# A change to a kernel

A Trainium2 kernel in raw Bass. Each change is traced through the code before it is run; then its result is given, and at the end why.

## The inputs

From the reference program:

~~~python
kernel_name = 'mk_flamingo_gated_d1_seqx_r8_9b323c'
~~~

The reference program's inputs, by name, type and shape:

~~~text
x: float32 [32, 64, 128]
ctx_1024: float32 [32, 64, 128]
mask_BxS2_bk0: bool [32, 64]
g_xattn: float32 [1]
g_ffn: float32 [1]
L0_xattn_g1: float32 [128]
L0_xattn_b1: float32 [128]
L0_xattn_g2: float32 [128]
L0_xattn_b2: float32 [128]
L0_xattn_Wq: float32 [128, 1024]
L0_xattn_Wkv: float32 [128, 2048]
L0_xattn_Wout: float32 [1024, 128]
L0_ffn_gate_w: float32 [8, 128]
L0_ffn_wi_gate: float32 [8, 512, 128]
L0_ffn_wi_up: float32 [8, 512, 128]
L0_ffn_wo: float32 [8, 128, 512]
~~~

## The kernel

This version passes the check below. Parts that the changes do not touch are left out, as marked.

~~~python
from contextlib import ExitStack
import concourse.bass as bass
from concourse import mybir
F32 = mybir.dt.float32
F32R = mybir.dt.float32r
BF16 = mybir.dt.bfloat16
U32 = mybir.dt.uint32
I32 = mybir.dt.int32
U8 = mybir.dt.uint8
ALU = mybir.AluOpType
ACT = mybir.ActivationFunctionType
AX_X = mybir.AxisListType.X
P = 128
B, S, D = 32, 64, 128
HEADS, DH = 16, 64
EPS = 1e-5
E, F = 8, 512
TOP_K = 2
N = B * S
CAP = max(int(N / E * 1.25), 1)
ROWS = TOP_K * CAP
SLOTS = E * ROWS
SCALE = 1.0 / float(DH) ** 0.5
MASKED = 1e30
GB = 4
NG = B // GB
HALVES = 2 * GB
PAIRS = 4
GT = GB * S
TC = GT // P
ROW = D + 1
EMPTY = float(1 << 22)
FC = F // P
SC = ROWS // P
NT = N // P
HEADS_OF_SLOT = {2: (0, 3), 3: (3, 6), 4: (6, 9), 5: (9, 12), 6: (12, 14), 7: (14, 16)}
assert ROWS % P == 0 and CAP <= 512 and NG % 2 == 0
def flamingo_block(nc, x, ctx_in, mask, g_xattn, g_ffn, g1, b1, g2, b2, Wq, Wkv, Wout,
                   gate_w, wi_gate, wi_up, wo, out):
    with ExitStack() as ctx:
        def sb(name, shape, dt=F32, scope=ctx):
            return scope.enter_context(nc.sbuf_tensor(name, shape, dt))
        def bank(name):
            return ctx.enter_context(nc.psum_tensor(name, [P, 512], F32))
        def sem(name):
            return ctx.enter_context(nc.semaphore(name))
# ... lines 47 to 49 left out
        y_tokens = nc.dram_tensor("y_tokens", (TOP_K * N, D), F32).ap()
        x1_tokens = nc.dram_tensor("x1_tokens", (N, D), F32).ap()
        ident = sb("ident", [P, P])
        before = sb("before", [P, P], BF16)
# ... lines 54 to 56 left out
        token_i = sb("token_i", [P, NT], I32)
        token_f = sb("token_f", [P, NT])
# ... lines 59 to 61 left out
        var_scale = sb("var_scale", [P, 1])
        var_eps = sb("var_eps", [P, 1])
        gate_t = sb("gate_t", [P, E])
        affine = sb("affine", [P, 2, D])
        gains = sb("gains", [P, 2])
        tanhs = sb("tanhs", [P, 2])
        A = sb("A", [P, 2, HEADS, D], F32R)
        Bw = sb("Bw", [P, 2, HEADS, D], F32R)
        tok = sb("tok", [P, 2, GB, D])
        X = sb("X", [P, 2, 2, GB, D], F32R)
        XT = sb("XT", [P, 2, 2, GB, P], F32R)
# ... lines 73 to 77 left out
        mask_g = sb("mask_g", [1, 2, GB, S], BF16)
# ... lines 79 to 84 left out
        x1 = sb("x1", [P, 2, TC, D])
# ... lines 86 to 109 left out
        wts_all = sb("wts_all", [P, NT, TOP_K])
        row_i = sb("row_i", [P, 2, SC], U32)
        with ExitStack() as first:
            wq_sb = sb("wq_sb", [P, HEADS * DH], F32, first)
            wkv_sb = sb("wkv_sb", [P, 2 * HEADS * DH], F32, first)
            wout_sb = sb("wout_sb", [P, HEADS // 2, D], F32, first)
            gate_sb = sb("gate_sb", [E, D], F32, first)
            w_t = sb("w_t", [P, 3 * HEADS // 2, P], F32, first)
            empty = sb("empty", [P, SC, ROW], F32, first)
        with ExitStack() as second:
            px = sb("px", [P, 2, 2, GB, HEADS, S], F32R, second)
            q = sb("q", [P, 2, 2, GB, HEADS, S], F32R, second)
        with ExitStack() as third:
            hid = sb("hid", [P, TOP_K, 2, FC, CAP], F32R, third)
            hid_full = sb("hid_full", [P, 4, CAP], F32, third)
            yet = sb("yet", [P, ROWS], F32, third)
            ye = sb("ye", [P, 2, SC, D], F32, third)
            silu = sb("silu", [P, 2, CAP], F32, third)
            xe_t = sb("xe_t", [P, 2, 2, SC * P], F32R, third)
            xe = sb("xe", [P, 2, SC, ROW], F32, third)
            ewt = sb("ewt", [P, 2, 3, 2, FC, P], F32R, third)
            ew = sb("ew", [P, 2, 3, FC, P], F32, third)
            x1_all = sb("x1_all", [P, NT, D], F32, third)
# ... lines 133 to 138 stand in the diff
        px_bank = bank("pxb")
        q_bank = [bank("q0"), bank("q1")]
# ... lines 141 to 147 stand in the diff
        const_step, consts = sem("const_step"), sem("consts")
        gate_copied, tanh_done = sem("gate_copied"), sem("tanh_done")
        wt_done, wt_copied = sem("wt_done"), sem("wt_copied")
        ab_done, ab_hi, ab_lo = sem("ab_done"), sem("ab_hi"), sem("ab_lo")
        gate_done = sem("gate_done")
        stats_step, rstd_step = sem("stats_step"), sem("rstd_step")
        normed_done, scaled_done, tok_done = sem("normed_done"), sem("scaled_done"), sem("tok_done")
        X_hi, X_lo = sem("X_hi"), sem("X_lo")
        xt_done, xt_hi, xt_lo = sem("xt_done"), sem("xt_hi"), sem("xt_lo")
        q_done, q_hi, q_lo = sem("q_done"), sem("q_hi"), sem("q_lo")
        mask_ready = sem("mask_ready")
        s_done, max_done, exp_done = sem("s_done"), sem("max_done"), sem("exp_done")
        recip_done, norm_done = sem("recip_done"), sem("norm_done")
        tr_done, tr_hi, tr_lo = sem("tr_done"), sem("tr_hi"), sem("tr_lo")
        px_done, px_hi, px_lo = sem("px_done"), sem("px_hi"), sem("px_lo")
        y_done, y_copied, yt_done = sem("y_done"), sem("y_copied"), sem("yt_done")
        x1_done, t_stats_step, t_rstd_step = sem("x1_done"), sem("t_stats_step"), sem("t_rstd_step")
        xn_done, xnt_done, xnt_copied = sem("xn_done"), sem("xnt_done"), sem("xnt_copied")
        logits_done, route_step, place_step = sem("logits_done"), sem("route_step"), sem("place_step")
        gap_done, ratio_done, wts_done = sem("gap_done"), sem("ratio_done"), sem("wts_done")
        onehot_done, pos_done, counts_step = sem("onehot_done"), sem("pos_done"), sem("counts_step")
        slot_done = sem("slot_done")
        x1_stored, in_x1, wts_kept = [sem("x1_stored0"), sem("x1_stored1")], sem("in_x1"), sem("wts_kept")
        scattered, xn_free = [sem("scattered0"), sem("scattered1")], sem("xn_free")
        in_ew = [sem("in_ew0"), sem("in_ew1")]
        in_xe = [sem("in_xe0"), sem("in_xe1")]
        turned, turned_hi, turned_lo, rows_done = sem("turned"), sem("turned_hi"), sem("turned_lo"), sem("rows_done")
        gu_done, silu_done, hid_done = sem("gu_done"), sem("silu_done"), sem("hid_done")
        hid_hi, hid_lo = sem("hid_hi"), [sem("hid_lo_first"), sem("hid_lo_second")]
# ... lines 177 to 183 stand in the diff
            body(0, 0, False, False, True, True)
            body(1, 1, True, False, True, True)
            with eng.Fori(1, NG // 2 - 1) as it:
                body(it * 2, 0, True, True, True, True)
                body(it * 2 + 1, 1, True, True, True, True)
            body(NG - 2, 0, True, True, False, True)
            body(NG - 1, 1, True, True, False, False)
        def experts(eng, body):
            body(0, 0, 1)
            body(1, 1, 2)
# ... lines 194 to 200 left out
        TURN_BANK = (tr_bank, r_bank, tr_bank, r_bank, tr_bank)
        BACK_BANK = (r_bank, tr_bank)
        Y_BANK = (px_bank, y_bank)
# ... lines 204 to 207 left out
        def turned_into(part, p, j):
            if j < 3:
                return flat(ewt[:, p, j, part])
            return xe_t[:, p, part, 0:512] if j == 3 else xe_t[:, p, part, 512:ROWS]
        def turn_bank(e, j):
            if isinstance(e, int) and e == 0:
                return (sc_bank[0], sc_bank[1], q_bank[0], r_bank, tr_bank)[j]
            return TURN_BANK[j]
        LAST = NG * HALVES
        block = ctx.enter_context(nc.Block())
        @block.sync
        def _(sp):
            def load_tok(n, p):
                sp.dma_start(tok[0:S, p], ctx_in[n * GB:(n + 1) * GB].rearrange("b s d -> s b d")).then_inc(in_tok[p], 16)
                sp.dma_start(tok[S:P, p], x[n * GB:(n + 1) * GB].rearrange("b s d -> s b d")).then_inc(in_tok[p], 16)
                sp.dma_start(mask_u8[:, p], mask[n * GB:(n + 1) * GB].rearrange("b s -> (b s)").unsqueeze(0)
                             ).then_inc(in_tok[p], 16)
# ... lines 225 to 233 stand in the diff
            load_resid(1, 1)
            sp.wait_ge(empty_ready, 2)
            for e in range(E):
                sp.dma_start(x_slots[e * ROWS:(e + 1) * ROWS, :].rearrange("(c p) d -> p c d", p=P),
                             empty[:]).then_inc(slots_empty, 16)
            for c in range(TOP_K * NT // 4):
                sp.dma_start(y_tokens[c * 512:(c + 1) * 512, :].rearrange("(c p) d -> p c d", p=P),
                             empty[:, 0:4, 0:D]).then_inc(slots_empty, 16)
            for n in range(2, 5):
                sp.wait_ge(xt_done, n - 1)
                sp.wait_ge(X_lo, n - 1)
                sp.wait_ge(mask_ready, n - 1)
                load_tok(n, n % 2)
            def store_x1(n, p):
                sp.wait_ge(x1_done, n + 1)
                sp.dma_start(x1_tokens[n * GT:(n + 1) * GT, :].rearrange("(c p) d -> p c d", p=P), x1[:, p]
                             ).then_inc(x1_stored[p], 16)
            for n in range(2, NG):
                p = n % 2
                store_x1(n - 2, p)
                if n + 3 < NG:
                    sp.wait_ge(xt_done, n + 2)
                    sp.wait_ge(X_lo, n + 2)
                    sp.wait_ge(mask_ready, n + 2)
                    load_tok(n + 3, 1 - p)
                sp.wait_ge(x1_stored[p], n // 2 * 16)
                sp.wait_ge(xn_done, (n - 1) * (TC + 1))
                load_resid(n, p)
                sp.wait_ge(scattered[p], n // 2 * 16 * TC * TOP_K)
                sp.sem_inc(xn_free, 1)
            def load_expert(e, p):
                for j, w in enumerate((wi_gate, wi_up)):
                    sp.dma_start(ew[:, p, j], w[bass.ds(e, 1)].rearrange("o (c p) d -> p (o c) d", p=P)
                                 ).then_inc(in_ew[p], 16)
                sp.dma_start(ew[:, p, 2], wo[bass.ds(e, 1)].rearrange("o d (c f) -> d (o c) f", c=FC)
                             ).then_inc(in_ew[p], 16)
            def load_inputs(e, p):
                sp.dma_start(xe[:, p], x_slots[bass.ds(e * ROWS, ROWS), :].rearrange("(c p) d -> p c d", p=P)
                             ).then_inc(in_xe[p], 16)
            sp.wait_ge(s_done, LAST)
# ... lines 274 to 277 left out
            for p in range(2):
                sp.wait_ge(scattered[p], 16 * TOP_K * NT // 2)
            load_inputs(0, 0)
            load_inputs(1, 1)
            for p in range(2):
                sp.wait_ge(x1_stored[p], NG // 2 * 16)
            sp.dma_start(x1_all[:], x1_tokens.rearrange("(c p) d -> p c d", p=P)).then_inc(in_x1, 16)
            def next_expert(e, p):
                sp.wait_ge(turned, e * TURNS + TURNS)
                load_expert(e + 2, p)
                sp.wait_ge(rows_done, e + 1)
                load_inputs(e + 2, p)
            with sp.Fori(0, E // 2 - 1) as it:
                next_expert(it * 2, 0)
                next_expert(it * 2 + 1, 1)
            sp.wait_ge(y_sent, 16 * SC * E)
            for r in range(4):
                for k in range(TOP_K):
                    row = k * N + r * 512
# ... lines 297 to 303 stand in the diff
        @block.gpsimd
        def _(pool):
            count = [0]
            def const(ins):
                ins.then_inc(const_step, 1)
                count[0] += 1
            for s in (wts_kept, counts_step, y_copied):
                pool.sem_inc(s, 1)
            pool.sem_inc(xn_free, 2)
            const(pool.memset(ident[:], 0.0))
            const(pool.memset(before[:], 0.0))
            pool.wait_ge(const_step, 2)
            const(pool.affine_select(out=ident[:], in_=ident[:], compare_op=ALU.not_equal, fill=1.0, base=0,
# ... lines 317 to 326 stand in the diff
            const(pool.iota(iota_i[:], [[1, E]], base=0, channel_multiplier=0))
            const(pool.iota(token_i[:], [[P, NT]], base=0, channel_multiplier=1))
# ... lines 329 to 339 stand in the diff
            pool.wait_ge(const_step, count[0])
            const(pool.tensor_copy(token_f[:], token_i[:]))
            const(pool.tensor_copy(iota_e[:], iota_i[:]))
            pool.wait_ge(const_step, count[0])
            pool.sem_inc(consts, 1)
            def ln_rstd(n):
                pool.wait_ge(stats_step, n * 2 * GB + 2 * GB)
                apart(pool)
                pool.tensor_scalar(var_adj[:], moments[:, :, 1], var_scale[:, 0:1], var_eps[:, 0:1],
                                   ALU.mult, ALU.add).then_inc(rstd_step, 1)
                pool.wait_ge(rstd_step, n * 2 + 1)
                pool.tensor_tensor(rstd[:], var_adj[:], minus_half[:], ALU.pow).then_inc(rstd_step, 1)
            def ln_gain(n, p):
                pool.wait_ge(normed_done, n + 1)
                pool.tensor_tensor(tok[:, p], tok[:, p], affine[:, 0:1, :].broadcast_to((P, GB, D)),
                                   ALU.mult).then_inc(scaled_done, 1)
            def ln_shift(n, p):
                pool.wait_ge(scaled_done, n + 1)
                pool.tensor_tensor(tok[:, p], tok[:, p], affine[:, 1:2, :].broadcast_to((P, GB, D)),
                                   ALU.add).then_inc(tok_done, 1)
            def split_tok(n, p):
                pool.wait_ge(X_hi, n + 1)
                pool.tensor_tensor(X[:, p, 1], tok[:, p], X[:, p, 0].bitcast(F32), ALU.subtract).then_inc(X_lo, 1)
            ln_rstd(0)
# ... lines 364 to 376 stand in the diff
                                   rsums[:, i % 2].unsqueeze(2).broadcast_to((P, PAIRS, P)), ALU.mult
                                   ).then_inc(norm_done, 1)
            def token_rstd(n):
                pool.wait_ge(t_stats_step, n * 2 * TC + 2 * TC)
                apart(pool)
                pool.tensor_scalar(t_var[:], t_moments[:, :, 1], EPS, None, ALU.add).then_inc(t_rstd_step, 1)
                pool.wait_ge(t_rstd_step, n * 2 + 1)
                pool.tensor_tensor(t_rstd[:], t_var[:], minus_half[:, 0:TC], ALU.pow).then_inc(t_rstd_step, 1)
            def number_tokens(n, p):
                pool.wait_ge(xn_free, n + 1)
                apart(pool)
                pool.tensor_copy(xn[:, p, :, D], token_f[:, bass.ds(n * TC, TC)]).then_inc(xn_done, 1)
            def count_tokens(n):
                pool.wait_ge(pos_done, n + 1)
                for c in range(TC):
                    pool.tensor_tensor(counts[:], counts[:], onehot[:, TOP_K * c:TOP_K * (c + 1), :].rearrange(
                        "p k e -> p (k e)"), ALU.add).then_inc(counts_step, 1)
# ... lines 394 to 396 left out
                pool.tensor_copy(wts_all[:, bass.ds(n * TC, TC), :], wts_g[:]).then_inc(wts_kept, 1)
# ... lines 398 to 406 left out
            pool.wait_ge(slots_empty, 16 * (E + TOP_K * NT // 4))
            def group(g, p, y, tail, ln, more):
                for i in range(HALVES):
# ... lines 410 to 413 left out
                    if ln and i == 1:
                        ln_rstd(g + 2)
                    if more and i == 2:
                        split_tok(g + 1, 1 - p)
                    if ln and i == 3:
                        ln_gain(g + 2, p)
                    if ln and i == 4:
                        ln_shift(g + 2, p)
# ... lines 422 to 450 left out
                        pool.wait_ge(y_sent, (e - 1) * 16 * SC)
                    pool.sem_inc(ye_free, 1)
                for f in range(FC):
                    hidden_rest(e, f)
                if not first:
                    rows_copied(e - 1)
                    for c in range(SC):
                        send_rows(e - 1, 1 - p, c)
            experts(pool, expert)
            pool.wait_ge(y_sent, (E - 1) * 16 * SC)
# ... lines 461 to 474 stand in the diff
                act.wait_ge(xt_done, n + 1)
                act.copy(flat(XT[:, p, 0]), src[:]).then_inc(xt_hi, 1)
            def X_round(n, p):
                if not (isinstance(n, int) and n < 2):
# ... lines 479 to 501 stand in the diff
                if not early:
                    act.wait_ge(tr_done, u - 1)
                for j in range(PAIRS):
                    act.activation(probs[:, r, j], sc_bank[r][:, j * P:(j + 1) * P], ACT.Exp,
                                   bias=neg_max[:, r, j:j + 1], accum_out=sums[:, r, j:j + 1]
                                   ).then_inc(exp_done, 1)
            def probs_round(v, i, early):
                act.wait_ge(tr_done, v + 1)
                if not early:
                    act.wait_ge(px_done, v - 1)
# ... lines 512 to 516 left out
            def copy_y(n):
                act.wait_ge(y_done, n + 1)
                act.copy(flat(yt[:]), y_bank[:, 0:GT]).then_inc(y_copied, 1)
            def copy_xnt(n):
                act.wait_ge(xnt_done, n + 1)
                act.copy(flat(xn_t[:]), r_bank[:, 0:GT]).then_inc(xnt_copied, 1)
# ... lines 523 to 525 left out
            act.wait_ge(slots_empty, 16 * (E + TOP_K * NT // 4))
            def group(g, p, y, tail, ln, more):
                start = isinstance(g, int) and g == 0
                for i in range(HALVES):
                    u = g * HALVES + i
                    softmax(u, i, start and i < 2)
                    if ln and i == 7:
                        xt_round(g + 2, p, r_bank)
                    if more:
                        q_round(g + 1, 1 - p, i)
                    if more and i == 1:
                        X_round(g + 1, 1 - p)
# ... lines 538 to 551 left out
            def turn_round(e, p, j):
                act.wait_ge(turned, e * TURNS + j + 1)
                dst = turned_into(0, p, j)
                act.copy(dst, turn_bank(e, j)[:, 0:dst.shape[1]]).then_inc(turned_hi, 1)
# ... lines 556 to 576 left out
                    if not (first and u == 0):
                        if u == 0:
                            hid_round(e - 1, UNITS - 1)
                        else:
                            hid_round(e, u - 1)
                    if u == 2 and not first:
                        copy_yet(e - 1, 1)
                    if u == 6:
                        copy_yet(e, 0)
                    if number is not None and u in TURN_AFTER:
                        turn_round(e + 1, 1 - p, TURN_AFTER[u])
# ... lines 588 to 602 stand in the diff
                    mm = pe.transpose(setup_banks[k][:, j * P:(j + 1) * P], src, ident[:])
                mm.then_inc(wt_done, 1)
            def transpose_tok(n, p, dst):
                pe.wait_ge(tok_done, n + 1)
# ... lines 607 to 620 stand in the diff
                    if k < 4:
# ... lines 622 to 628 stand in the diff
                    pe.wait_ge(q_lo, n * 8 + k - 1)
                for h in (2 * k, 2 * k + 1):
# ... lines 631 to 642 stand in the diff
                    pe.wait_ge(mask_ready, g + 1)
                if i < 2:
                    pe.wait_ge(q_lo, g * 8 + 4 * i + 4)
                if not early:
                    pe.wait_ge(exp_done, (u - 1) * PAIRS)
                s = sc_bank[i % 2][:].rearrange("p (j k) -> p j k", j=PAIRS)
                pe.matmul(s[:, :, 0:S], ones[0:1, :], mask_g[:, p, b:b + 1].broadcast_to((1, PAIRS, S)),
                          start=True, stop=False, skip_group_check=True)
                for j in range(PAIRS):
                    h = 2 * (PAIRS * hf + j)
                    mm = product(s[:, j], lambda a: flat(q[:, p, a, b, h:h + 2]), lambda c: XT[:, p, c, b], P,
                                 start=False, stop=j == PAIRS - 1, skip_group_check=True)
                mm.then_inc(s_done, 1)
            def transpose_probs(v, i, early):
# ... lines 657 to 659 left out
                for j in range(PAIRS):
                    mm = pe.transpose(tr_bank[:, j * P:(j + 1) * P], probs[:, i % 2, j], ident[:])
                mm.then_inc(tr_done, 1)
# ... lines 663 to 671 left out
            def out_heads(n, p, h0, h1):
                if h0 == 0:
                    pe.wait_ge(px_lo, n * HALVES + HALVES)
                    pe.wait_ge(y_copied, n + 1)
                for h in range(h0, h1):
                    mm = product(y_bank[:, 0:GT], lambda a: Bw[:, a, h], lambda b: px[:, p, b, :, h], GT,
                                 start=h == 0, stop=h == HEADS - 1)
                if h1 == HEADS:
                    mm.then_inc(y_done, 1)
            def transpose_y(n):
                pe.wait_ge(y_copied, n + 2)
                for c in range(TC):
                    mm = pe.transpose(r_bank[:, c * P:(c + 1) * P], yt[:, c], ident[:])
                mm.then_inc(yt_done, 1)
            def transpose_xn(n, p):
                pe.wait_ge(xn_done, n * (TC + 1) + TC + 1)
                for c in range(TC):
                    mm = pe.transpose(r_bank[:, c * P:(c + 1) * P], xn[:, p, c, 0:D], ident[:])
                mm.then_inc(xnt_done, 1)
            def route_logits(n):
                pe.wait_ge(xnt_copied, n + 1)
                for c in range(TC):
                    mm = pe.matmul(r_bank[:, c * E:(c + 1) * E], xn_t[:, c], gate_t[:], start=True, stop=True)
                mm.then_inc(logits_done, 1)
            def positions(n):
                pe.wait_ge(onehot_done, n + 1)
                pe.wait_ge(counts_step, n * TC + 1)
                for c in range(TC):
                    o = r_bank[:, 64 + c * TOP_K * E:64 + (c + 1) * TOP_K * E]
# ... lines 701 to 704 left out
                    mm = pe.matmul(o, ones[:], counts[:], start=False, stop=True)
                mm.then_inc(pos_done, 1)
            def group(g, p, y, tail, ln, more):
                start = isinstance(g, int) and g == 0
                for i in range(HALVES):
# ... lines 710 to 712 left out
                    if ln and i == 7:
                        if tail:
                            pe.wait_ge(slot_done, g - 1)
                        transpose_tok(g + 2, p, r_bank)
                    if more:
                        if i == 0:
                            pe.wait_ge(xt_lo, g + 2)
                        project(g + 1, 1 - p, i)
# ... lines 721 to 743 left out
            out_heads(NG - 1, 1, 0, HEADS)
            positions(NG - 2)
            def turn(e, p, j, number):
# ... lines 747 to 757 left out
                chunks = (ew[:, p, j, c] for c in range(FC)) if j < 3 else (
                    xe[:, p, c, 0:D] for c in range((j - 3) * 4, min(SC, (j - 2) * 4)))
                for c, chunk in enumerate(chunks):
                    mm = pe.transpose(turn_bank(e, j)[:, c * P:(c + 1) * P], chunk, ident[:])
                mm.then_inc(turned, 1)
# ... lines 763 to 773 left out
            def gate_up(e, p, u):
# ... lines 775 to 777 left out
                for j, b in enumerate((sc_bank[u % 2], q_bank[u % 2])):
                    mm = product(b[:, 0:CAP], lambda a: ewt[:, p, j, a, f],
                                 lambda c: xe_t[:, p, c, k * CAP:(k + 1) * CAP], CAP)
                mm.then_inc(gu_done, 1)
            def down(e, p, k, f):
# ... lines 783 to 785 left out
                mm = product(Y_BANK[k][:, 0:CAP], lambda a: ewt[:, p, 2, a, f], lambda b: hid[:, k, b, f], CAP,
                             start=f == 0, stop=f == FC - 1)
                if f == FC - 1:
                    mm.then_inc(yet_done, 1)
            def turn_back(e, piece, last=False):
# ... lines 791 to 794 left out
                for c in range(4 * piece, min(SC, 4 * piece + 4)):
                    mm = pe.transpose(BACK_BANK[piece][:, c % 4 * P:(c % 4 + 1) * P], yet[:, c * P:(c + 1) * P],
                                      ident[:])
                mm.then_inc(ye_done, 1)
# ... lines 799 to 817 left out
        def _(dve):
            def ln_stats(n, p, loads):
                dve.wait_ge(in_tok[p], loads * 48)
                for b in range(GB):
                    dve.bn_stats(stats[:, b], tok[:, p, b]).then_inc(stats_step, 1)
                dve.wait_ge(stats_step, n * 2 * GB + GB)
                if not isinstance(n, int):
                    apart(dve)
                for b in range(GB):
                    dve.bn_aggr(moments[:, b], stats[:, b]).then_inc(stats_step, 1)
            def ln_normalise(n, p):
                dve.wait_ge(rstd_step, n * 2 + 2)
                for b in range(GB):
                    ins = dve.tensor_scalar(tok[:, p, b], tok[:, p, b], moments[:, b, 0:1], rstd[:, b:b + 1],
                                            ALU.subtract, ALU.mult)
                ins.then_inc(normed_done, 1)
            def rest(out_lo, full, hi, wait_for, value, done, scale=None):
                dve.wait_ge(wait_for, value)
                if scale is None:
                    dve.tensor_tensor(out_lo, full, hi.bitcast(F32), ALU.subtract).then_inc(done, 1)
                else:
                    dve.scalar_tensor_tensor(out_lo, full, scale, hi.bitcast(F32), ALU.mult, ALU.subtract
                                             ).then_inc(done, 1)
            def xt_rest(n, p, src):
                rest(flat(XT[:, p, 1]), src[:], flat(XT[:, p, 0]), xt_hi, n + 1, xt_lo)
# ... lines 843 to 862 stand in the diff
                    ins = dve.tensor_tensor(q[:, p, 1, :, h, :],
                                            q_bank[k % 2][:, (h % 2) * GT:(h % 2 + 1) * GT].rearrange(
# ... lines 865 to 872 stand in the diff
                    dve.wait_ge(norm_done, u - 1)
                dve.tensor_reduce(neg_max[:, i % 2], sc_bank[i % 2][:].rearrange("p (j k) -> p j k", j=PAIRS),
                                  AX_X, ALU.max, negate=True).then_inc(max_done, 1)
            def row_recip(u, i):
                dve.wait_ge(exp_done, (u + 1) * PAIRS)
                dve.reciprocal(rsums[:, i % 2], sums[:, i % 2]).then_inc(recip_done, 1)
            def px_rest(v, p, i):
                b, hf = divmod(i, 2)
                rest(flat(px[:, p, 1, b, 8 * hf:8 * hf + 8]), px_bank[:], flat(px[:, p, 0, b, 8 * hf:8 * hf + 8]),
                     px_hi, v + 1, px_lo)
            def probs_rest(v, i):
                rest(probs_t[:, i % 2, 1], tr_bank[:], probs_t[:, i % 2, 0], tr_hi, v + 1, tr_lo)
            def residual(n, p, nh):
                dve.wait_ge(yt_done, n + 1)
                dve.wait_ge(in_resid[p], nh * 16 + 16)
                dve.scalar_tensor_tensor(flat(x1[:, p]), r_bank[:, 0:GT], tanhs[:, 0:1], flat(x1[:, p]),
                                         ALU.mult, ALU.add).then_inc(x1_done, 1)
# ... lines 890 to 896 left out
            def token_norm(n, p):
                dve.wait_ge(t_rstd_step, n * 2 + 2)
                dve.wait_ge(xn_free, n + 1)
                for c in range(TC):
                    dve.tensor_scalar(xn[:, p, c, 0:D], x1[:, p, c], t_moments[:, c, 0:1], t_rstd[:, c:c + 1],
                                      ALU.subtract, ALU.mult).then_inc(xn_done, 1)
            ROUTE = 6
            def route(n):
# ... lines 905 to 911 left out
                step(dve.tensor_copy(flat(logits[:]), r_bank[:, 0:TC * E]))
# ... lines 913 to 923 left out
            def place(n, p):
# ... lines 925 to 932 left out
                step(dve.tensor_tensor(placed[:], r_bank[:, 64:64 + TC * TOP_K * E].rearrange(
                         "p (c e) -> p c e", e=E), onehot[:], ALU.mult),
                     dve.tensor_scalar(ratio1[:], ratio[:], 1.0, None, ALU.add),
                     dve.scalar_tensor_tensor(base[:], choice[:], float(ROWS), k_offset[:], ALU.mult, ALU.add))
                step(dve.tensor_reduce(pos[:], placed[:], AX_X, ALU.add),
                     dve.reciprocal(wts[:, :, 0], ratio1[:]))
                step(dve.tensor_tensor(base_k[:], base[:], pos[:], ALU.add),
                     dve.tensor_scalar(valid[:], pos[:], float(CAP), None, ALU.is_lt),
                     dve.tensor_tensor(wts[:, :, 1], ratio[:], wts[:, :, 0], ALU.mult))
                step(dve.scalar_tensor_tensor(moved[:], base_k[:], float(-SLOTS), valid[:], ALU.add, ALU.mult))
                dve.tensor_scalar(slot[:, p], moved[:], float(SLOTS), None, ALU.add).then_inc(slot_done, 1)
                dve.wait_ge(wts_kept, n + 1)
                dve.tensor_scalar(wts_g[:], wts[:], tanhs[:, 1:2], None, ALU.mult).then_inc(wts_done, 1)
                assert done[0] == PLACE
            dve.wait_ge(tanh_done, 1)
            dve.wait_ge(consts, 1)
            half = [None]
            def group(g, p, y, tail, ln, more):
                start = isinstance(g, int) and g == 0
                gh = g // 2 if isinstance(g, int) else half[0]
                for i in range(HALVES):
                    u = g * HALVES + i
                    row_recip(u, i)
                    if ln and i == 7:
                        xt_rest(g + 2, p, r_bank)
                    if more:
                        q_rest(g + 1, 1 - p, i)
# ... lines 960 to 969 left out
                    if ln and i == 1:
                        ln_stats(g + 2, p, gh + 2)
                    if more and i == 3:
                        group_mask(g + 1, 1 - p)
                    if tail and i == 3:
                        route(g - 2)
                    if ln and i == 2:
                        ln_normalise(g + 2, p)
# ... lines 978 to 995 left out
            def turn_rest(e, p, j):
                dst, hi = turned_into(1, p, j), turned_into(0, p, j)
                rest(dst, turn_bank(e, j)[:, 0:dst.shape[1]], hi, turned_hi, e * TURNS + j + 1, turned_lo)
# ... lines 999 to 1007 left out
            def hidden_rest(e, f):
                rest(hid[:, 1, 1, f], hid_full[:, f], hid[:, 1, 0, f], hid_hi, e * UNITS + FC + f + 1, hid_lo[1])
            def copy_rows(e, p, piece):
                dve.wait_ge(ye_done, e * 2 + piece + 1)
                dst = flat(ye[:, p, 4 * piece:min(SC, 4 * piece + 4)])
                dve.tensor_copy(dst, BACK_BANK[piece][:, 0:dst.shape[1]]).then_inc(ye_copied, 1)
            def expert(e, p, number):
                first = isinstance(e, int) and e == 0
                for u in range(UNITS):
# ... lines 1017 to 1019 left out
                    dve.tensor_tensor(hid_full[:, u % 4], silu[:, u % 2], q_bank[u % 2][:, 0:CAP], ALU.mult
# ... lines 1021 to 1032 left out
                    dve.wait_ge(ye_free, e)
                dve.tensor_tensor(row_i[:, p], xe[:, p, :, D], row_offset[:], ALU.add).then_inc(rows_done, 1)
            experts(dve, expert)
            hidden_rest(E - 1, FC - 1)
            dve.wait_ge(ye_free, E - 1)
            copy_rows(E - 1, 1, 0)
            copy_rows(E - 1, 1, 1)
            dve.wait_ge(in_x1, 16)
            dve.wait_ge(wts_kept, NG + 1)
            for r in range(4):
                dve.wait_ge(picked[r], 16 * TOP_K)
# ... lines 1044 to 1053 stand in the diff
_OUT = ((32, 64, 128), 'float32')
def kernel(**inputs):
    import numpy as _np
    import concourse.bacc as _bacc
    from concourse import mybir as _mybir
    from concourse.bass_utils import run_bass_kernel_spmd as _run
    nc = _bacc.Bacc("TRN2", target_bir_lowering=False, num_devices=1)
    arrays, args = {}, []
    for name in _INS:
        a = _np.ascontiguousarray(inputs[name])
        arrays[f"in_{name}_dram"] = a
# ... lines 1065 to 1069 left out
~~~

## The check

Each version is built for the chip and then run in the instruction-level simulator with its race detector on. The run must end, and the outputs must be finite and agree with the reference within bounds. A version can fail by a data race, a semaphore race, a deadlock, NaN or inf, wrong values, a read of memory that it has not written, or a refusal by the build. The simulator fills memory that was never written with NaN and refuses most reads of bytes that still belong to an earlier tile. The race detector takes semaphore waits and drains, with what follows from them, as order. Queue order serves between TensorE's matmuls and transposes, except in the row-tile case below; on another engine it does not order a compute instruction's write after an earlier compute instruction's read, whatever the distance. It also counts as data races, when nothing orders them, two engines on one PSUM bank and 32-partition quadrant, reads included; two matmuls from different row tiles of one tiling mode into one bank and quadrant; and two Pool instructions in which different Q7 cores both read or both write the same 16 partitions, the cores being counted from each operand's start partition. A wait on an engine's compute instruction covers its earlier compute instructions. Most reads of SBUF or PSUM bytes last written under another tensor's name are refused, padding included.

## Change 1, to the kernel above

~~~diff
--- before.py
+++ after.py
@@ -133,6 +133,7 @@
         with ExitStack() as fourth:
             y_pick = sb("y_pick", [P, TOP_K, NT, D], F32, fourth)
             part = sb("part", [P, NT, D], F32, fourth)
+            scaled = sb("scaled", [P, NT, D], F32, fourth)
             final = sb("final", [P, NT, D], F32, fourth)
         sc_bank = [bank("sc0"), bank("sc1")]
         tr_bank = bank("tr")
@@ -141,7 +142,10 @@
         y_bank = bank("yb")
         r_bank = bank("rb")
         setup_banks = [sc_bank[0], sc_bank[1], tr_bank, px_bank, q_bank[0], q_bank[1]]
-        in_qkv, in_wout, in_affine, in_small = sem("in_qkv"), sem("in_wout"), sem("in_affine"), sem("in_small")
+        SETUP_ORDER = (("queries", 0), ("queries", 1), ("output weights", 4), ("output weights", 5),
+                       ("queries", 2), ("queries", 3), ("output weights", 6), ("output weights", 7),
+                       ("queries", 4), ("queries", 5), ("queries", 6), ("queries", 7))
+        in_q, in_k, in_v, in_wout, in_affine, in_small = sem("in_q"), sem("in_k"), sem("in_v"), sem("in_wout"), sem("in_affine"), sem("in_small")
         in_tok = [sem("in_tok0"), sem("in_tok1")]
         in_resid = [sem("in_resid0"), sem("in_resid1")]
         empty_ready, slots_empty = sem("empty_ready"), sem("slots_empty")
@@ -177,7 +181,7 @@
         yet_done, yet_copied, ye_done, ye_copied, ye_free, y_sent = sem("yet_done"), sem("yet_copied"), sem("ye_done"), sem("ye_copied"), sem("ye_free"), sem("y_sent")
         waits_met = sem("waits_met")
         picked = [sem(f"picked{r}") for r in range(4)]
-        part_done, final_done, stored = sem("part_done"), sem("final_done"), sem("stored")
+        part_done, scaled2_done, final_done, stored = sem("part_done"), sem("scaled2_done"), sem("final_done"), sem("stored")
         def apart(eng):
             eng.sem_inc(waits_met, 1)
         def schedule(eng, body):
@@ -225,9 +229,10 @@
             def load_resid(n, p):
                 sp.dma_start(x1[:, p], x_flat[n * GT:(n + 1) * GT, :].rearrange("(c p) d -> p c d", p=P)
                              ).then_inc(in_resid[p], 16)
-            sp.dma_start(wq_sb[:], Wq).then_inc(in_qkv, 16)
+            sp.dma_start(wq_sb[:], Wq).then_inc(in_q, 16)
             load_tok(0, 0)
-            sp.dma_start(wkv_sb[:], Wkv).then_inc(in_qkv, 16)
+            sp.dma_start(wkv_sb[:, 0:HEADS * DH], Wkv[:, 0:HEADS * DH]).then_inc(in_k, 16)
+            sp.dma_start(wkv_sb[:, HEADS * DH:], Wkv[:, HEADS * DH:]).then_inc(in_v, 16)
             sp.dma_start(wout_sb[:], Wout.rearrange("(c p) e -> p c e", p=P)).then_inc(in_wout, 16)
             load_tok(1, 1)
             load_resid(0, 0)
@@ -297,7 +302,7 @@
                     sp.dma_start(y_pick[:, k, 4 * r:4 * r + 4], y_tokens[row:row + 512, :].rearrange(
                         "(c p) d -> p c d", p=P)).then_inc(picked[r], 16)
             for r in range(4):
-                sp.wait_ge(final_done, 4 * r + 4)
+                sp.wait_ge(final_done, r + 1)
                 sp.dma_start(out_flat[r * 512:(r + 1) * 512, :].rearrange("(c p) d -> p c d", p=P),
                              final[:, 4 * r:4 * r + 4]).then_inc(stored, 16)
             sp.wait_ge(stored, 64)
@@ -317,10 +322,12 @@
                                      pattern=[[-1, P]], channel_multiplier=1))
             const(pool.affine_select(out=before[:], in_=before[:], compare_op=ALU.is_ge, fill=1.0, base=0,
                                      pattern=[[-1, P]], channel_multiplier=1))
-            for j, g in enumerate((g1, b1)):
-                pool.dma_start(affine[0:S, j], g.partition_broadcast(S)).then_inc(in_affine, 16)
-            for j, g in enumerate((g2, b2)):
-                pool.dma_start(affine[S:P, j], g.partition_broadcast(S)).then_inc(in_affine, 16)
+            const(pool.memset(var_scale[:], 1.0))
+            const(pool.memset(var_eps[:], EPS))
+            pool.wait_ge(const_step, count[0])
+            const(pool.memset(var_scale[S:P], 1.0 + EPS))
+            const(pool.memset(var_eps[S:P], EPS * EPS))
+            pool.wait_ge(const_step, count[0])
             const(pool.memset(ones[:], 1.0))
             const(pool.memset(counts[:], 0.0))
             const(pool.memset(minus_half[:], -0.5))
@@ -329,11 +336,6 @@
             for k in range(TC * TOP_K):
                 const(pool.memset(k_offset[:, k:k + 1], float(k % TOP_K * CAP)))
             const(pool.memset(row_offset[:], 0.0))
-            const(pool.memset(var_scale[:], 1.0))
-            const(pool.memset(var_eps[:], EPS))
-            pool.wait_ge(const_step, count[0])
-            const(pool.memset(var_scale[S:P], 1.0 + EPS))
-            const(pool.memset(var_eps[S:P], EPS * EPS))
             pool.wait_ge(const_step, count[0])
             const(pool.affine_select(out=row_offset[:], in_=row_offset[:], compare_op=ALU.is_gt, fill=float(N),
                                      base=CAP, pattern=[[-P, SC]], channel_multiplier=-1))
@@ -364,13 +366,13 @@
             pool.wait_ge(in_affine, 4 * 16)
             ln_gain(0, 0)
             ln_shift(0, 0)
-            ln_rstd(1)
-            ln_gain(1, 1)
-            ln_shift(1, 1)
             split_tok(0, 0)
             pool.memset(empty[:], 0.0).then_inc(empty_ready, 1)
             pool.wait_ge(empty_ready, 1)
             pool.memset(empty[:, :, D:ROW], EMPTY).then_inc(empty_ready, 1)
+            ln_rstd(1)
+            ln_gain(1, 1)
+            ln_shift(1, 1)
             def normalise(u, i):
                 pool.wait_ge(recip_done, u + 1)
                 pool.tensor_tensor(probs[:, i % 2], probs[:, i % 2],
@@ -461,14 +463,24 @@
             rows_copied(E - 1)
             for c in range(SC):
                 send_rows(E - 1, 1, c)
+            for r in range(4):
+                quarter = slice(4 * r, 4 * r + 4)
+                pool.wait_ge(part_done, 4 * r + 4)
+                pool.wait_ge(scaled2_done, 4 * r + 4)
+                pool.tensor_tensor(final[:, quarter], part[:, quarter], scaled[:, quarter], ALU.add
+                                   ).then_inc(final_done, 1)
         @block.scalar
         def _(act):
+            for j, g in enumerate((g1, b1)):
+                act.dma_start(affine[0:S, j], g.partition_broadcast(S)).then_inc(in_affine, 16)
+            for j, g in enumerate((g2, b2)):
+                act.dma_start(affine[S:P, j], g.partition_broadcast(S)).then_inc(in_affine, 16)
             act.dma_start(gains[:, 0:1], g_xattn.partition_broadcast(P)).then_inc(in_small, 16)
             act.dma_start(gains[:, 1:2], g_ffn.partition_broadcast(P)).then_inc(in_small, 16)
             act.dma_start(gate_sb[:], gate_w).then_inc(in_small, 16)
             act.wait_ge(in_small, 48)
             act.activation(tanhs[:], gains[:], ACT.Tanh).then_inc(tanh_done, 1)
-            for k in range(6):
+            def copy_wt(k):
                 act.wait_ge(wt_done, k + 1)
                 act.copy(flat(w_t[:, 4 * k:4 * k + 4]), setup_banks[k][:]).then_inc(wt_copied, 1)
             def xt_round(n, p, src):
@@ -479,23 +491,30 @@
                     act.wait_ge(px_done, (n - 1) * HALVES)
                 act.wait_ge(tok_done, n + 1)
                 act.copy(X[:, p, 0], tok[:, p]).then_inc(X_hi, 1)
-            X_round(0, 0)
-            xt_round(0, 0, r_bank)
             def ab_round(k):
                 act.wait_ge(ab_done, k + 1)
                 h0 = 8 * (k % 4 // 2) + k % 2
                 dst = (A if k < 4 else Bw)[:, 0, h0:h0 + 7:2]
-                act.activation(dst, setup_banks[k % 6][:].rearrange("p (h d) -> p h d", h=4), ACT.Copy,
+                act.activation(dst, setup_banks[k % 4][:].rearrange("p (h d) -> p h d", h=4), ACT.Copy,
                                scale=SCALE if k < 4 else 1.0).then_inc(ab_hi, 1)
-            for k in range(8):
-                ab_round(k)
-            xt_round(1, 1, y_bank)
             def q_round(n, p, k):
                 act.wait_ge(q_done, n * 8 + k + 1)
                 act.copy(q[:, p, 0, :, 2 * k:2 * k + 2, :].rearrange("p b h s -> p h b s"),
                          q_bank[k % 2][:].rearrange("p (h b s) -> p h b s", h=2, b=GB)).then_inc(q_hi, 1)
-            for k in range(8):
-                q_round(0, 0, k)
+            for k in range(4):
+                copy_wt(k)
+            for k in range(4):
+                ab_round(k)
+            copy_wt(4)
+            copy_wt(5)
+            X_round(0, 0)
+            xt_round(0, 0, r_bank)
+            for what, k in SETUP_ORDER:
+                if what == "queries":
+                    q_round(0, 0, k)
+                else:
+                    ab_round(k)
+            xt_round(1, 1, y_bank)
             def softmax(u, i, early):
                 r = i % 2
                 act.wait_ge(max_done, u + 1)
@@ -588,15 +607,19 @@
             experts(act, expert)
             hid_round(E - 1, UNITS - 1)
             copy_yet(E - 1, 1)
+            act.wait_ge(wts_kept, NG + 1)
+            for r in range(4):
+                act.wait_ge(picked[r], 16 * TOP_K)
+                for c in range(4 * r, 4 * r + 4):
+                    act.activation(scaled[:, c], y_pick[:, 1, c], ACT.Copy, scale=wts_all[:, c, 1:2]
+                                   ).then_inc(scaled2_done, 1)
         @block.tensor
         def _(pe):
             def product(o, w, v, n, start=True, stop=True, **kw):
                 for t, (a, b) in enumerate(((0, 0), (0, 1), (1, 0))):
                     mm = pe.matmul(o, w(a), v(b), start=start and t == 0, stop=stop and t == 2, **kw)
                 return mm
-            pe.wait_ge(consts, 1)
-            pe.wait_ge(in_qkv, 32)
-            for k in range(6):
+            def transpose_w(k):
                 for j in range(4):
                     c = 4 * k + j
                     src = wq_sb[:, c * P:(c + 1) * P] if c < 8 else wkv_sb[:, (c - 8) * P:(c - 7) * P]
@@ -607,14 +630,7 @@
                 for b in range(GB):
                     mm = pe.transpose(dst[:, b * P:(b + 1) * P], tok[:, p, b], ident[:])
                 mm.then_inc(xt_done, 1)
-            transpose_tok(0, 0, r_bank)
-            pe.wait_ge(in_small, 48)
-            pe.transpose(y_bank[:, 0:E], gate_sb[:], ident[0:E, 0:E]).then_inc(gate_done, 1)
-            pe.wait_ge(in_wout, 16)
-            pe.wait_ge(wt_copied, 6)
-            for k in range(8):
-                if k >= 6:
-                    pe.wait_ge(ab_lo, k - 5)
+            def combine_weights(k):
                 for j in range(4):
                     h = 8 * (k % 4 // 2) + 2 * j + k % 2
                     rows = slice(DH * (h % 2), DH * (h % 2) + DH)
@@ -622,7 +638,7 @@
                         lhs, rhs = w_t[rows, h // 2], w_t[rows, 8 + h // 2]
                     else:
                         lhs, rhs = w_t[rows, 16 + h // 2], wout_sb[rows, h // 2]
-                    mm = pe.matmul(setup_banks[k % 6][:, j * P:(j + 1) * P], lhs, rhs, start=True, stop=True)
+                    mm = pe.matmul(setup_banks[k % 4][:, j * P:(j + 1) * P], lhs, rhs, start=True, stop=True)
                 mm.then_inc(ab_done, 1)
             def project(n, p, k, fresh=False):
                 if not fresh:
@@ -631,12 +647,36 @@
                     mm = product(q_bank[k % 2][:, (h % 2) * GT:(h % 2 + 1) * GT], lambda a: A[:, a, h],
                                  lambda b: XT[:, p, b, :, S:P], GT)
                 mm.then_inc(q_done, 1)
+            pe.wait_ge(const_step, 4)
+            pe.wait_ge(in_q, 16)
+            transpose_w(0)
+            transpose_w(1)
+            pe.wait_ge(in_k, 16)
+            transpose_w(2)
+            transpose_w(3)
+            pe.wait_ge(wt_copied, 4)
+            for k in range(4):
+                combine_weights(k)
+            pe.wait_ge(in_v, 16)
+            transpose_w(4)
+            transpose_w(5)
+            pe.wait_ge(in_small, 48)
+            pe.transpose(y_bank[:, 0:E], gate_sb[:], ident[0:E, 0:E]).then_inc(gate_done, 1)
+            transpose_tok(0, 0, r_bank)
+            pe.wait_ge(in_wout, 16)
+            pe.wait_ge(wt_copied, 6)
+            pe.wait_ge(ab_lo, 4)
+            pe.wait_ge(xt_lo, 1)
+            for what, k in SETUP_ORDER:
+                if what == "queries":
+                    project(0, 0, k, fresh=k < 2)
+                else:
+                    pe.wait_ge(ab_lo, k - 3)
+                    combine_weights(k)
             pe.wait_ge(gate_copied, 1)
             transpose_tok(1, 1, y_bank)
+            pe.wait_ge(consts, 1)
             pe.wait_ge(ab_lo, 8)
-            pe.wait_ge(xt_lo, 1)
-            for k in range(8):
-                project(0, 0, k, fresh=k < 2)
             def scores(g, p, u, i, early):
                 b, hf = divmod(i, 2)
                 if i == 0:
@@ -843,20 +883,6 @@
             def group_mask(n, p):
                 dve.tensor_scalar(mask_g[:, p].rearrange("a b s -> a (b s)"), mask_u8[:, p], MASKED, MASKED,
                                   ALU.mult, ALU.subtract).then_inc(mask_ready, 1)
-            ln_stats(0, 0, 1)
-            ln_normalise(0, 0)
-            group_mask(0, 0)
-            ln_stats(1, 1, 1)
-            ln_normalise(1, 1)
-            dve.wait_ge(gate_done, 1)
-            dve.tensor_copy(gate_t[:], y_bank[:, 0:E]).then_inc(gate_copied, 1)
-            xt_rest(0, 0, r_bank)
-            for k in range(8):
-                dst = A if k < 4 else Bw
-                h0 = 8 * (k % 4 // 2) + k % 2
-                rest(dst[:, 1, h0:h0 + 7:2], setup_banks[k % 6][:].rearrange("p (h d) -> p h d", h=4),
-                     dst[:, 0, h0:h0 + 7:2], ab_hi, k + 1, ab_lo, SCALE if k < 4 else None)
-            xt_rest(1, 1, y_bank)
             def q_rest(n, p, k):
                 dve.wait_ge(q_hi, n * 8 + k + 1)
                 for h in (2 * k, 2 * k + 1):
@@ -865,8 +891,29 @@
                                                 "p (b s) -> p b s", b=GB),
                                             q[:, p, 0, :, h, :].bitcast(F32), ALU.subtract)
                 ins.then_inc(q_lo, 1)
-            for k in range(8):
-                q_rest(0, 0, k)
+            def ab_rest(k):
+                dst = A if k < 4 else Bw
+                h0 = 8 * (k % 4 // 2) + k % 2
+                rest(dst[:, 1, h0:h0 + 7:2], setup_banks[k % 4][:].rearrange("p (h d) -> p h d", h=4),
+                     dst[:, 0, h0:h0 + 7:2], ab_hi, k + 1, ab_lo, SCALE if k < 4 else None)
+            ln_stats(0, 0, 1)
+            group_mask(0, 0)
+            ln_normalise(0, 0)
+            for k in range(4):
+                ab_rest(k)
+            dve.wait_ge(gate_done, 1)
+            dve.tensor_copy(gate_t[:], y_bank[:, 0:E]).then_inc(gate_copied, 1)
+            xt_rest(0, 0, r_bank)
+            for what, k in SETUP_ORDER:
+                if what == "queries":
+                    q_rest(0, 0, k)
+                else:
+                    ab_rest(k)
+                if (what, k) == ("queries", 1):
+                    ln_stats(1, 1, 1)
+                if (what, k) == ("queries", 3):
+                    ln_normalise(1, 1)
+            xt_rest(1, 1, y_bank)
             def row_max(u, i, early):
                 dve.wait_ge(s_done, u + 1)
                 if not early:
@@ -1044,10 +1091,6 @@
                 for c in range(4 * r, 4 * r + 4):
                     dve.scalar_tensor_tensor(part[:, c], y_pick[:, 0, c], wts_all[:, c, 0:1], x1_all[:, c],
                                              ALU.mult, ALU.add).then_inc(part_done, 1)
-                dve.wait_ge(part_done, 4 * r + 4)
-                for c in range(4 * r, 4 * r + 4):
-                    dve.scalar_tensor_tensor(final[:, c], y_pick[:, 1, c], wts_all[:, c, 1:2], part[:, c],
-                                             ALU.mult, ALU.add).then_inc(final_done, 1)
 _INS = ['x', 'ctx_1024', 'mask_BxS2_bk0', 'g_xattn', 'g_ffn', 'L0_xattn_g1', 'L0_xattn_b1', 'L0_xattn_g2',
         'L0_xattn_b2', 'L0_xattn_Wq', 'L0_xattn_Wkv', 'L0_xattn_Wout', 'L0_ffn_gate_w', 'L0_ffn_wi_gate',
         'L0_ffn_wi_up', 'L0_ffn_wo']
~~~

### Trace

1. Hunks in order.
- A `scaled` tensor [P, NT, D] is added to the `fourth` scope, 16*128*4 = 8192 bytes per partition.
- `SETUP_ORDER` is added; `in_qkv` becomes `in_q`, `in_k`, `in_v`; `scaled2_done` is new.
- SP splits the Wkv load. The store waits become `final_done >= r + 1`.
- Pool: the affine loads move to the ACT queue, the `var_scale`/`var_eps` memsets move up, `ln_rstd(1)` and its followers move below `empty`, and Pool now makes `final`.
- ACT: `copy_wt`, `ab_round` (bank `k % 4`), `SETUP_ORDER`, and scaling at the tail.
- PE: `transpose_w`, `combine_weights` (bank `k % 4`), reordered setup, `const_step >= 4`.
- DVE: the same reorder; its second tail operation is removed.

2. Semaphore and SBUF space. Net new semaphores: three replace one, plus `scaled2_done`, so +3. The printed names come to roughly 125, against the 256 on the core in the Trainium skill's overview, of which some are reserved. `fourth` holds y_pick 16384 + part 8192 + scaled 8192 + final 8192 = 40960 bytes. `third` alone has hid 2*2*4*640*4 = 40960 (CAP = 640? N/E*1.25 = 320, so CAP 320 and hid 20480), ewt 2*3*2*4*128*4 = 24576, xe_t 2*2*640*4 = 10240, x1_all 8192, ew 12288 and more, over 80 KiB. If the scopes overlay, `fourth` is not the largest.

3. Overlay question: does `scaled` start on bytes that `third` tensors still use, x1_all above all? `fourth` is opened after `third` closes, so it may overlay from the same base. The order in `third` is hid 20480, hid_full 4*320*4 = 5120, yet 2560, ye 2*5*128*4 = 5120, silu 2560, xe_t 10240, xe 2*5*129*4 = 5160, ewt 24576, ew 12288, x1_all 8192.
- Offsets: hid 0–20480, hid_full –25600, yet –28160, ye –33280, silu –35840, xe_t –46080, xe –51240, then ewt, ew and x1_all above.
- After the change: y_pick 0–16384, part –24576, scaled –32768, final –40960. Before it, final lay at 24576–32768.
- x1_all sits clear of all of them.

4. Who last touches the overlaid bytes? `scaled` covers hid_full's tail (24576–25600), yet, and ye up to 32768. `final` covers ye's last 512 bytes, silu, and xe_t up to 40960.
- ACT writes `scaled` after `picked[r] >= 32`. SP issues those loads after `sp.wait_ge(y_sent, 16 * SC * E)`, so every send from ye has landed.
- The sends followed copy_rows on DVE (ye), which followed turn_back (reads yet), which followed down of the last expert (hid). down needs hid_lo, so hid_full was read by DVE's hidden_rest before it. The last copy_yet on ACT wrote yet.
- All of these are reached through semaphores from y_sent. silu readers (DVE's hid_full product) and xe_t readers (gate_up) precede hid, hence down.
- Pool's write of `final` waits `part_done` and `scaled2_done`, both behind `picked`. Closed by that y_sent wait.

5. Tail run by hand. ACT waits `wts_kept >= NG + 1` = 9; Pool starts it at 1 and adds one per group, the same value DVE waits for. For r = 0, ACT makes c = 0..3, so `scaled2_done` reaches 4; DVE's `part_done` reaches 4; Pool adds and `final_done` = 1; SP waits 1. For r = 3 the values are 16, 16 and 4. `part[c] + wts1*y_pick1` is the former sum. `scale=wts_all[:, c, 1:2]` is a [P, 1] fp32 SBUF operand, which ACTIVATE takes as a pointer. Pool reads and writes SBUF only. Every wait is on a total with a single producer engine, so no mixed increments arise.

6. Affine loads. ACT issues four onto `in_affine`; Pool waits 64. `affine` is only read after that, `g.partition_broadcast` is unchanged, and ACT's HWDGE needs no cast. Is everything added before tanh harmless? `in_small` still gets 48.

7. Constants. PE waits `const_step >= 4`. Pool's first four increments: memset ident, memset before, then after a wait for 2 the two affine_selects. Could another increment stand in? The next instructions, `memset(var_scale)` and `memset(var_eps)`, also raise `const_step` with no wait between them and the affine_selects.
- So 4 could in principle be reached by {memset, memset, affine_select before, memset var_scale} without the ident select. All are on Pool, whose queue is a strict FIFO, and "a wait on an engine's compute instruction covers its earlier compute instructions". The fourth increment from one engine in order is that of the `before` select, so ident is complete.
- Pool's own waits on `count[0]` take several increments per wait, each the total issued so far. Later `sem_inc(consts)` still follows everything.

8. Moved memsets. var_scale full, then a wait on `count[0]`, then the [S:P] half: the overlapping write is ordered by that wait. A second wait follows. The next wait before row_offset's affine_select still stands, so its memset is ordered. Pool start partition 64 is unchanged from before.

9. Other consumers of `consts`: DVE waits `consts` before groups; PE waits it after the setup. PE setup uses only ident. Pool's ln_rstd uses its own constants after its const waits. ACT's setup touches no constants.

10. w_t setup. PE: transposes k = 0..3 into sc0, sc1, tr, px with wt_done 1..4; ACT copies 0..3. c = 8..15 for k = 2, 3 are wkv columns 0..1023, which is the K half of HEADS*DH = 1024, so `in_k` covers it. k = 4, 5 read the V half after `in_v`. `wt_copied >= 4` precedes combine 0..3 writing banks 0..3, so the copies have read them. Transposes 4, 5 use setup_banks[4], [5] = q0, q1, untouched so far.

11. A rounds. ACT ab_round(0..3) waits ab_done; DVE ab_rest(0..3) waits ab_hi k+1 and raises ab_lo. ACT reads then DVE reads the same bank, ordered by ab_hi. Then copy_wt(4), (5) wait wt_done 5, 6. DVE first does ln_stats(0), group_mask(0), ln_normalise(0), needing Pool's ln_rstd(0), which needs stats only. group_mask's tensor was covered by in_tok (48), waited in ln_stats.

12. X_round(0,0) on ACT waits tok_done 1: Pool ln_gain after normed_done and in_affine, whose DMAs ACT issued first. xt_round(0,0) waits xt_done 1; PE's transpose_tok(0) waits tok_done 1. The gate transpose precedes it into y_bank; DVE copies gate_t, then xt_rest(0). r_bank has no other user yet.

13. Setup order on PE: `wt_copied >= 6` means q0, q1 are read by ACT, so project(0), (1) with fresh may write. `ab_lo >= 4` and `xt_lo >= 1` cover A and XT.
- Output weights 4: waits `ab_lo >= 1`, 5: `>= 2`, 6: `>= 3`, 7: `>= 4`; all satisfied. Bank k % 4 = 0..3, last read by DVE ab_rest(0..3). Closed by the earlier `ab_lo >= 4`.
- w_t[16 + h//2] holds V from copies 4, 5, covered by wt_copied 6.
- project(0,0,2) waits q_lo >= 1, the printed `n * 8 + k - 1`; k = 7 waits 6. DVE follows the same SETUP_ORDER, so no cycle: PE q0,q1,o4,o5,q2 needs DVE q_rest(0), reached after xt_rest(0).

14. DVE inserts ln_stats(1,1,1) after query 1 and ln_normalise(1,1) after query 3. ln_stats(1) overwrites `stats` and `moments`. Who still reads moments? Pool's ln_rstd(0) and DVE's own ln_normalise(0).
- Pool's read: ln_normalise(0) waits rstd_step 2, so it is complete. DVE against itself: ln_normalise(0) reads moments[:, b, 0:1], and bn_aggr(1) later writes them; queue order does not order that write after an earlier read. `ln_normalise` ends with normed_done; tok_done, X/xt transposes, then xt_hi, waited by DVE in xt_rest(0), follow from it. So the read is ordered through normed_done → Pool → tok_done → PE → ACT → DVE.
- `stats`: bn_stats(1) after bn_aggr(0)'s read; stats_step 8 was awaited by Pool, then rstd_step 2 by DVE. Closed.

15. Pool's ln_rstd(1) writes `var_adj`, `rstd`. DVE ln_normalise(0) reads rstd; Pool waits stats_step 16, after DVE's later bn_aggr(1). In-order increments cover it, and ln_gain(0) already waited normed_done. The stats_step wait of 8 in Pool with DVE racing ahead: increments 9 onward come after rstd_step 2. Does Pool block before ln_rstd(1)? split_tok(0) waits X_hi 1 from ACT, which needs only tok_done 1; the `empty` memsets follow. `empty` feeds SP, whose later loads do not gate setup: load_tok(1) is issued earlier.

16. Does ln_rstd(1) deadlock? It needs DVE past query 1: q_rest(0), (1) need q_hi, from ACT past xt_round(0), from PE. None need Pool's second LN. ln_normalise(1) after query 3 waits rstd_step 4. PE's transpose_tok(1) waits tok_done 2 and gate_copied, ACT's xt_round(1) follows all of SETUP_ORDER on both, DVE likewise. Consistent.

17. y_bank: transpose_tok(1) writes after gate_copied. xt_rest(1) ends it; out_heads waits y_copied 1 (given by Pool), yet comes well after scores. xt_lo 2 is waited at `project(g + 1)`, i == 0. Setup banks: scores write sc0, sc1 after `ab_lo >= 8`, printed before scores; tr and px likewise. q_bank's q_lo for project(1,...) is at `n * 8 + k - 1`, here k + 7. Score u = 0 waits q_lo 4 at the printed line, and X's `xt` under g = 0 was waited.

18. q and XT writes: `q` lies in `second`, overlaying `first` (wq_sb, wkv_sb, w_t, empty). px 2*2*4*16*64*4 = 65536 bytes comes first, q at 65536–131072. `first`: wq 4096, wkv 8192, wout 4096, gate 512, w_t 24*512 = 12288, empty 2580: 31764 in all. So q does not touch it and q_round between combine steps is safe. px lies over it; px writes follow `ab_lo >= 8` on PE, and the printed `slots_empty` waits on ACT and Pool cover `empty`.

19. wkv split: destination `wkv_sb[:, HEADS*DH:]` and source columns have equal shapes [128, 1024]. The ACT `Copy` of copy_wt writes fp32 w_t. PE queue order serves two matmul groups with rows of different halves (rows 0–63, 64–127): combine uses one parity per k, since h % 2 = k % 2, so different row tiles go to different k and banks. Across k, k and k + 4 share parity with bank k % 4; before, k % 6 also did. Bank 0 after transposes: full-array against half-row matmul, with wt_copied between. Good.

20. The forecast is a pass. Riskiest access: `ln_stats(1,1,1)` rewriting `moments` and `stats` in the middle of setup, closed by the xt_hi wait in `xt_rest(0, 0, r_bank)` and by `rstd_step`; next is `const_step >= 4`, closed by the increments all coming from Pool in order.

Verdict before the run: it passes the check (chance of passing: 77 in 100).

### Result

The version passed the check.

## Why change 1 passed

A near version failed with a data race:

~~~text
RaceCondition: Serialization hazard (Pool instruction with Q7 core 0 writing SBUF partitions 64-79 then Pool instruction with Q7 core 4 writing SBUF partitions 64-79): the earlier instruction is Pool instruction #13 and engine Pool is only synchronized with Pool instructions through #11 when the current instruction issues; two Q7 cores both reading, or both writing, the same 16 SBUF partitions at the same time can corrupt data and hang the Pool engine (seen on trn2 hardware). Make the Pool engine wait for the earlier instruction's completion before it issues the current one.
Earlier instruction:
[cut]
~~~

From that version to this one:

~~~diff
--- before.py
+++ after.py
@@ -328,4 +328,5 @@
             const(pool.memset(var_scale[S:P], 1.0 + EPS))
             const(pool.memset(var_eps[S:P], EPS * EPS))
+            pool.wait_ge(const_step, count[0])
             const(pool.memset(ones[:], 1.0))
             const(pool.memset(counts[:], 0.0))
~~~

The easiest break is in Pool's constant setup. The change moves `const(pool.memset(var_scale[S:P], 1.0 + EPS))` and `const(pool.memset(var_eps[S:P], EPS * EPS))` ahead of `const(pool.memset(ones[:], 1.0))`. These start at partition 64, so Q7 core 0 writes partitions 64-79; a memset starting at partition 0 has core 4 write them. The check's rule, repeated in the message, forbids two Q7 cores both writing the same 16 partitions in unordered Pool instructions, even in different tensors. The Trainium skill's GPSIMD page also says consecutive Pool instructions are no barrier between cores.

The line that holds it is the second `pool.wait_ge(const_step, count[0])`, after the two half memsets. The near version differs only in lacking it, and its run stopped on core 0 writing 64-79 against core 4 writing 64-79, with Pool synchronized only through #11 while the earlier instruction is #13. The instructions are cut off; likely #13 is one of the half memsets and the later one is the memset of `ones`.

In the earlier kernel the half memsets stood directly before the `pool.wait_ge(const_step, count[0])` that precedes the `row_offset` affine_select, and that wait protected them. The message calls the pattern harmful on trn2; neither version's chip behaviour was run.

The trace in hindsight. The forecast was right, but the deciding hazard was not reached. Step 8 noted "A second wait follows" and treated the overlapping write inside `var_scale` and the `row_offset` memset, and it called start partition 64 unchanged; it never asked which Q7 cores write partitions 64-79, before or after. Step 20 therefore named "`ln_stats(1,1,1)` rewriting `moments` and `stats`" as the riskiest access, while the near run shows the Pool wait to be the fragile one.

Step 15 is false where X_hi 1 comes from ACT "which needs only tok_done 1": `X_round(0, 0)` now queues behind `copy_wt` 0 to 5 and `ab_round` 0 to 3, so it also needs `wt_done` 6 and `ab_done` 4. No cycle results, since PE's part needs only `const_step` 4, loads and `wt_copied` 4, which ACT's own earlier copies give. Step 2 also miscounts: the printed semaphore names come to 102 after the change, not roughly 125.

The pass settles the doubts on setup order, overlays and the tail in the simulator.

To carry over. When Pool instructions whose operands start at partition 64 are moved next to ones starting at partition 0, count the Q7 cores from each operand's start and check that a completion wait separates them, even when the tensors differ.
